# A change to a kernel

A Trainium2 kernel in Tile. Each change is traced through the code before it is run; then its result is given, and at the end why.

## The kernel

This version passes the check below.

~~~python
import math
from contextlib import ExitStack
import numpy as np
import concourse.bass as bass
import concourse.tile as tile
from concourse import mybir
from concourse.masks import make_identity
from concourse._compat import with_exitstack
F32 = mybir.dt.float32
BF16 = mybir.dt.bfloat16
I32 = mybir.dt.int32
AF = mybir.ActivationFunctionType
ALU = mybir.AluOpType
AX = mybir.AxisListType
PSUM = bass.MemoryType.PSUM
DRAM = bass.MemoryType.DRAM
P = 128
H, D = 16, 16
NG, HG = 4, 4
E = H * D
NE, TOP_K = 8, 2
FF = 1024
NBUCKET, MAX_DIST = 80, 200
CH = 512
NEAR = 2
EDGE = (NEAR + 1) * P - 1
STRIP = 2 * EDGE + 2
WIN = (2 * NEAR + 1) * P
FAR_ROW, SHIFT_ROW = D, D + 8
EPS = 1e-5
def bucket_of(rel):
    rel = np.asarray(rel, np.int32)
    nb = NBUCKET // 2
    exact = nb // 2
    dist = np.abs(rel)
    large = np.log(np.maximum(dist, 1).astype(np.float32) / np.float32(exact))
    large = large / np.float32(math.log(MAX_DIST / exact)) * np.float32(nb - exact)
    large = np.minimum((np.float32(exact) + large).astype(np.int32), nb - 1)
    return (rel > 0) * nb + np.where(dist < exact, dist, large)
def capacity(tokens):
    return max(int(1.25 * (tokens * TOP_K / NE)), 4)
def fallback_rows(tokens):
    return max(-(-(tokens - capacity(tokens)) // P) * P, P)
@with_exitstack
def tile_attention_moe(
    ctx: ExitStack,
    tc: tile.TileContext,
    x: bass.AP,
    wq: bass.AP,
    wk: bass.AP,
    wv: bass.AP,
    wo: bass.AP,
    bq: bass.AP,
    kcl: bass.AP,
    kcr: bass.AP,
    bv: bass.AP,
    gru_w: bass.AP,
    gru_b: bass.AP,
    gru_c: bass.AP,
    rel: bass.AP,
    wr: bass.AP,
    w1: bass.AP,
    b1: bass.AP,
    w2: bass.AP,
    b2: bass.AP,
    fw1: bass.AP,
    fw2: bass.AP,
    fb2: bass.AP,
    out: bass.AP,
):
    nc = tc.nc
    B, N, _ = x.shape
    T = B * N
    NI = N // P
    NCH = N // CH
    IPC = CH // P
    NK = E // P
    NF = FF // P
    CAP = capacity(T)
    assert CAP % P == 0 and N % CH == 0
    FB0 = NE * CAP
    ROWS = FB0 + fallback_rows(T)
    NT = T // P
    keep = ctx.enter_context(tc.tile_pool(name="keep", bufs=1))
    dram = ctx.enter_context(tc.tile_pool(name="dram", bufs=1, space=DRAM))
    x1d = dram.tile([T, E], F32, name="x1d")
    xd = dram.tile([ROWS, E], F32, name="xd")
    yd = dram.tile([ROWS, E], F32, name="yd")
    ident = keep.tile([P, P], F32, name="ident")
    make_identity(nc, ident)
    slot_i = [keep.tile([P, NT], I32, name=f"slot_i{k}") for k in range(TOP_K)]
    wgt = [keep.tile([P, NT], F32, name=f"wgt{k}") for k in range(TOP_K)]
    n_fell = keep.tile([P, 1], I32, name="n_fell")
    neghalf = keep.tile([P, NI], F32, name="neghalf")
    nc.vector.memset(neghalf, -0.5)
    def layernorm(ypool, ys, outs, tag):
        n = len(ys)
        mv = ypool.tile([P, n, 2], F32, tag=f"mv{tag}", name="mv")
        for t, y in enumerate(ys):
            st = ypool.tile([P, 6], F32, tag=f"st{tag}", name="st")
            nc.vector.bn_stats(st, y)
            nc.vector.bn_aggr(mv[:, t, :], st)
        rstd = ypool.tile([P, n], F32, tag=f"rstd{tag}", name="rstd")
        nc.vector.tensor_scalar(rstd, mv[:, :, 1], EPS, None, ALU.add)
        rs = ypool.tile([P, n], F32, tag=f"rs{tag}", name="rs")
        nc.gpsimd.tensor_tensor(rs, rstd, neghalf[:, :n], ALU.pow)
        for t, (y, o) in enumerate(zip(ys, outs)):
            nc.vector.tensor_scalar(
                o, y, mv[:, t, 0:1], rs[:, t : t + 1], ALU.subtract, ALU.mult
            )
    with ExitStack() as at:
        cst = at.enter_context(tc.tile_pool(name="cst", bufs=1))
        perb = at.enter_context(tc.tile_pool(name="perb", bufs=2))
        once = at.enter_context(tc.tile_pool(name="once", bufs=1))
        work = at.enter_context(tc.tile_pool(name="work", bufs=2))
        rt = at.enter_context(tc.tile_pool(name="rt", bufs=1))
        ps_s = at.enter_context(tc.tile_pool(name="ps_s", bufs=2, space=PSUM))
        ps_1 = at.enter_context(tc.tile_pool(name="ps_1", bufs=3, space=PSUM))
        ps_o = at.enter_context(tc.tile_pool(name="ps_o", bufs=1, space=PSUM))
        def bank(name):
            return ps_1.tile([P, CH], F32, tag="bank", name=name)
        def load_x(b):
            xt = perb.tile([P, NI, E], F32, tag="xt", name=f"xt{b}")
            nc.sync.dma_start(out=xt, in_=x[b].rearrange("(t p) e -> p t e", p=P))
            return xt
        xt_first = load_x(0)
        wq_sb = cst.tile([P, NK, NG * P], F32, name="wq_sb")
        wk_sb = cst.tile([P, NK, NG * P], F32, name="wk_sb")
        wv_sb = cst.tile([P, NK, E], F32, name="wv_sb")
        wo_sb = cst.tile([P, NG, E], F32, name="wo_sb")
        wr_sb = cst.tile([P, NK, NE], F32, name="wr_sb")
        for sb, src in ((wq_sb, wq), (wk_sb, wk), (wv_sb, wv), (wo_sb, wo), (wr_sb, wr)):
            nc.sync.dma_start(out=sb, in_=src.rearrange("(k p) m -> p k m", p=P))
        bq_sb = cst.tile([P, NG], F32, name="bq_sb")
        nc.sync.dma_start(out=bq_sb, in_=bq)
        kcl_sb = cst.tile([9, NG * P], F32, name="kcl_sb")
        nc.sync.dma_start(out=kcl_sb, in_=kcl)
        kcr_sb = cst.tile([9, N], F32, name="kcr_sb")
        nc.sync.dma_start(out=kcr_sb, in_=kcr)
        bv_sb = cst.tile([P, E], F32, name="bv_sb")
        nc.sync.dma_start(out=bv_sb, in_=bv.to_broadcast([P, E]))
        gc_sb = cst.tile([P, H], F32, name="gc_sb")
        nc.sync.dma_start(out=gc_sb, in_=gru_c.to_broadcast([P, H]))
        gb_ld = cst.tile([P, 2, 4], F32, name="gb_ld")
        nc.sync.dma_start(
            out=gb_ld.rearrange("p g o -> p (g o)"), in_=gru_b.to_broadcast([P, 8])
        )
        gw_ld = cst.tile([P, 2, 4], F32, name="gw_ld")
        nc.sync.dma_start(out=gw_ld.rearrange("p g o -> p (g o)"), in_=gru_w)
        scale = 1.0 / math.sqrt(D)
        nc.vector.tensor_scalar(wq_sb, wq_sb, scale, None, ALU.mult)
        nc.vector.tensor_scalar(bq_sb, bq_sb, scale, None, ALU.mult)
        gs = cst.tile([P, 2], F32, name="gs")
        nc.vector.tensor_reduce(gs, gw_ld, AX.X, ALU.add)
        gb = cst.tile([P, 2], F32, name="gb")
        nc.vector.tensor_reduce(gb, gb_ld, AX.X, ALU.add)
        wg = cst.tile([P, NK, H, 2], F32, name="wg")
        nc.vector.tensor_copy(
            wg.rearrange("p k h g -> p (k h) g"),
            gs.unsqueeze(1).to_broadcast([P, NK * H, 2]),
        )
        for base, sign in ((0, 1), (D - 1, -1)):
            nc.gpsimd.affine_select(
                out=wg, in_=wg, compare_op=ALU.is_ge, fill=0.0, base=base,
                pattern=[[sign * P, NK], [-sign * D, H], [0, 2]], channel_multiplier=sign,
            )
        anti = cst.tile([P, P], F32, name="anti")
        nc.gpsimd.memset(anti, 0.0)
        nc.gpsimd.affine_select(
            out=anti, in_=anti, compare_op=ALU.not_equal, fill=1.0, base=-(P - 1),
            pattern=[[1, P]], channel_multiplier=1,
        )
        ones = cst.tile([P, P], F32, name="ones")
        nc.gpsimd.memset(ones, 1.0)
        later = cst.tile([P, P], F32, name="later")
        nc.gpsimd.memset(later, -1.0)
        nc.gpsimd.affine_select(
            out=later, in_=later, compare_op=ALU.is_gt, fill=0.0, base=0,
            pattern=[[-1, P]], channel_multiplier=1,
        )
        sel = cst.tile([P, HG, 32], F32, name="sel")
        nc.gpsimd.memset(sel, 0.0)
        nc.gpsimd.affine_select(
            out=sel, in_=sel, compare_op=ALU.not_equal, fill=1.0, base=-D,
            pattern=[[-32, HG], [0, 32]], channel_multiplier=1,
        )
        rank = cst.tile([P, NE], F32, name="rank")
        nc.gpsimd.iota(
            rank, pattern=[[-1, NE]], base=NE, channel_multiplier=0,
            allow_small_or_imprecise_dtypes=True,
        )
        stripd = dram.tile([H, STRIP], F32, name="stripd")
        bias = cst.tile([P, H, WIN], F32, name="bias")
        emb = work.tile([NBUCKET, H], F32, tag="osb", name="emb")
        nc.sync.dma_start(out=emb, in_=rel)
        pe = bank("pe")
        nc.tensor.transpose(pe[:H, :NBUCKET], emb, ident[:NBUCKET, :NBUCKET])
        embT = work.tile([H, NBUCKET], F32, tag="qT", name="embT")
        nc.vector.tensor_copy(embT, pe[:H, :NBUCKET])
        strip = work.tile([H, STRIP], F32, tag="kT", name="strip")
        buckets = bucket_of(np.arange(STRIP) - EDGE)
        cuts = [0, *(np.flatnonzero(np.diff(buckets)) + 1), STRIP]
        for lo, hi in zip(cuts[:-1], cuts[1:]):
            bk = int(buckets[lo])
            nc.vector.tensor_copy(
                strip[:, int(lo) : int(hi)],
                embT[:, bk : bk + 1].to_broadcast([H, int(hi - lo)]),
            )
        nc.sync.dma_start(out=stripd, in_=strip)
        sd = stripd[:, :]
        nc.sync.dma_start(
            out=bias,
            in_=bass.AP(sd.tensor, sd.offset, [[1, P], [STRIP, H], [1, WIN]]),
        )
        far = bucket_of(np.arange(NEAR * P + 1, N))
        farn = bucket_of(-np.arange(NEAR * P + 1, N))
        assert len(set(far)) == 1 and len(set(farn)) == 1
        cfar = cst.tile([P, 2, H], F32, name="cfar")
        for s, bk in enumerate((int(farn[0]), int(far[0]))):
            nc.sync.dma_start(out=cfar[:, s, :], in_=rel[bk : bk + 1, :].to_broadcast([P, H]))
        farw = cst.tile([P, NI, H, NI], F32, name="farw")
        nc.gpsimd.memset(farw, 0.0)
        for i in range(NI):
            for s, (lo, hi) in enumerate(((0, i - NEAR), (i + NEAR + 1, NI))):
                if hi > lo:
                    nc.gpsimd.tensor_copy(
                        farw[:, i, :, lo:hi],
                        cfar[:, s, :].unsqueeze(2).to_broadcast([P, H, hi - lo]),
                    )
        a_rows = [cst.tile([P, IPC, HG, 32], F32, name=f"a_rows{i}") for i in range(2)]
        m_rows = [cst.tile([P, IPC, HG, 32], F32, name=f"m_rows{i}") for i in range(2)]
        for t in (*a_rows, *m_rows):
            nc.gpsimd.memset(t, 0.0)
        incl = [cst.tile([P, NE + 1, NI], F32, name=f"incl{i}") for i in range(2)]
        o_acc = ps_o.tile([P, CH], F32, name="o_acc")
        nc.vector.memset(o_acc, 0.0)
        zero = work.tile([P, 1, E], F32, tag="osb", name="zero")
        nc.gpsimd.memset(zero, 0.0)
        for rows in (xd, yd[FB0:ROWS, :]):
            per = rows.shape[0] // P
            spread = rows.rearrange("(p n) e -> p n e", p=P)
            for lo in range(0, per, 32):
                n = min(32, per - lo)
                nc.sync.dma_start(
                    out=spread[:, lo : lo + n, :], in_=zero.to_broadcast([P, n, E])
                )
        def prologue(b, xt):
            xT = once.tile([P, NK, N], F32, tag="xT", name=f"xT{b}")
            for k in range(NK):
                for c in range(NCH):
                    pt = bank("pt")
                    for i in range(IPC):
                        nc.tensor.transpose(
                            pt[:, i * P : (i + 1) * P],
                            xt[:, c * IPC + i, k * P : (k + 1) * P],
                            ident,
                        )
                    nc.scalar.copy(xT[:, k, c * CH : (c + 1) * CH], pt)
            pg = bank("pg")
            pgv = pg[:, : NI * 2 * H].rearrange("p (t m) -> p t m", t=NI)
            for t in range(NI):
                for k in range(NK):
                    nc.tensor.matmul(
                        pgv[:, t, :],
                        xT[:, k, t * P : (t + 1) * P],
                        wg[:, k].rearrange("p h g -> p (h g)"),
                        start=(k == 0),
                        stop=(k == NK - 1),
                    )
            z = work.tile([P, NI * H, 2], F32, tag="qT", name="z")
            nc.vector.tensor_tensor(
                z,
                pg[:, : NI * 2 * H].rearrange("p (m g) -> p m g", g=2),
                gb.unsqueeze(1).to_broadcast([P, NI * H, 2]),
                ALU.add,
            )
            nc.scalar.activation(z, z, AF.Tanh, scale=0.5)
            nc.vector.tensor_scalar(z, z, 0.5, 0.5, ALU.mult, ALU.add)
            g = rt.tile([P, NI, H], F32, tag="g", name="g", bufs=2)
            nc.vector.tensor_tensor(
                g,
                z[:, :, 1].rearrange("p (t h) -> p t h", t=NI),
                gc_sb.unsqueeze(1).to_broadcast([P, NI, H]),
                ALU.mult,
            )
            gf = g.rearrange("p t h -> p (t h)")
            nc.vector.scalar_tensor_tensor(gf, gf, 1.0, z[:, :, 0], ALU.subtract, ALU.mult)
            nc.vector.tensor_scalar(gf, gf, 2.0, None, ALU.add)
            pr = bank("pr")
            nc.tensor.matmul(pr[:, : NI * H], anti, gf, start=True, stop=True)
            grev = rt.tile([P, NI, H], F32, tag="grev", name="grev", bufs=2)
            nc.vector.tensor_copy(grev.rearrange("p t h -> p (t h)"), pr[:, : NI * H])
            v = perb.tile([P, NI, H, D + 1], F32, tag="v", name=f"v{b}")
            nc.gpsimd.memset(v[:, :, :, D : D + 1], 1.0)
            for j in range(0, NI, 2):
                pv = bank("pv")
                pvv = pv.rearrange("p (j e) -> p j e", j=2)
                for jj in range(2):
                    for k in range(NK):
                        nc.tensor.matmul(
                            pvv[:, jj, :],
                            xT[:, k, (j + jj) * P : (j + jj + 1) * P],
                            wv_sb[:, k, :],
                            start=(k == 0),
                            stop=(k == NK - 1),
                        )
                for jj in range(2):
                    nc.vector.tensor_tensor(
                        v[:, j + jj, :, 0:D],
                        pvv[:, jj, :].rearrange("p (h d) -> p h d", h=H),
                        bv_sb.rearrange("p (h d) -> p h d", h=H),
                        ALU.add,
                    )
            return xT, g, grev, v
        def attend(b, xT, g, grev, v):
            oT = once.tile([P, NG, N], F32, tag="oT", name=f"oT{b}")
            for hg in range(NG):
                hs = slice(hg * HG, (hg + 1) * HG)
                cols = slice(hg * P, (hg + 1) * P)
                kT = work.tile([P, N], F32, tag="kT", name=f"kT{b}_{hg}")
                for c in range(NCH):
                    cs = slice(c * CH, (c + 1) * CH)
                    pk = bank("pk")
                    for k in range(NK):
                        nc.tensor.matmul(
                            pk, wk_sb[:, k, cols], xT[:, k, cs], start=(k == 0), stop=False
                        )
                    nc.tensor.matmul(
                        pk, kcl_sb[:, cols], kcr_sb[:, cs], start=False, stop=True
                    )
                    nc.scalar.copy(kT[:, cs], pk)
                kb = work.tile([P, N], BF16, tag="kb", name=f"kb{b}_{hg}")
                nc.gpsimd.tensor_copy(kb, kT)
                biasb = work.tile([P, HG, WIN], BF16, tag="biasb", name=f"biasb{b}_{hg}")
                nc.gpsimd.tensor_copy(biasb, bias[:, hs, :])
                for c in range(NCH):
                    cs = slice(c * CH, (c + 1) * CH)
                    n = (b * NG + hg) * NCH + c
                    is_ = slice(c * IPC, (c + 1) * IPC)
                    dg = work.tile([P, IPC, HG, P], F32, tag="dg", name=f"dg{n}")
                    nc.gpsimd.tensor_tensor(
                        dg,
                        anti.unsqueeze(1).unsqueeze(1).to_broadcast([P, IPC, HG, P]),
                        grev[:, is_, hs].unsqueeze(3).to_broadcast([P, IPC, HG, P]),
                        ALU.mult,
                    )
                    dgb = work.tile([P, IPC, HG, P], BF16, tag="dgb", name=f"dgb{n}")
                    nc.gpsimd.tensor_copy(dgb, dg)
                    ar = a_rows[n % 2]
                    nc.vector.tensor_tensor(
                        ar[:, :, :, FAR_ROW : FAR_ROW + NI],
                        farw[:, is_, hs, :],
                        g[:, is_, hs].unsqueeze(3).to_broadcast([P, IPC, HG, NI]),
                        ALU.mult,
                    )
                    pq = bank("pq")
                    for k in range(NK):
                        nc.tensor.matmul(
                            pq, wq_sb[:, k, cols], xT[:, k, cs], start=(k == 0), stop=False
                        )
                    for i in range(IPC):
                        nc.tensor.matmul(
                            pq[:, i * P : (i + 1) * P],
                            ar[:, i].rearrange("p h m -> p (h m)"),
                            ident,
                            start=False,
                            stop=(i == IPC - 1),
                        )
                    qT = work.tile([P, CH], F32, tag="qT", name=f"qT{n}")
                    nc.scalar.activation(
                        qT, pq, AF.Identity, bias=bq_sb[:, hg : hg + 1], scale=1.0
                    )
                    qb = work.tile([P, CH], BF16, tag="qb", name=f"qb{n}")
                    nc.gpsimd.tensor_copy(qb, qT)
                    mh = work.tile([P, IPC, HG, NCH], F32, tag="mh", name=f"mh{n}")
                    for i in range(IPC):
                        qi = c * IPC + i
                        for hh in range(HG):
                            rows = slice(hh * 32, (hh + 1) * 32)
                            for kc in range(NCH):
                                lo = max(qi - NEAR, kc * IPC)
                                hi = min(qi + NEAR + 1, (kc + 1) * IPC)
                                pm = bank("pm")
                                nc.tensor.matmul(
                                    pm,
                                    qb[rows, i * P : (i + 1) * P],
                                    kb[rows, kc * CH : (kc + 1) * CH],
                                    start=True,
                                    stop=(hi <= lo),
                                )
                                if hi > lo:
                                    nc.tensor.matmul(
                                        pm[:, (lo - kc * IPC) * P : (hi - kc * IPC) * P],
                                        dgb[:, i, hh, :],
                                        biasb[
                                            :, hh,
                                            (lo - qi + NEAR) * P : (hi - qi + NEAR) * P,
                                        ],
                                        start=False,
                                        stop=True,
                                    )
                                nc.vector.tensor_reduce(
                                    mh[:, i, hh, kc : kc + 1], pm, AX.X, ALU.max
                                )
                    mr = m_rows[n % 2]
                    nc.vector.tensor_reduce(
                        mr[:, :, :, SHIFT_ROW], mh, AX.X, ALU.max, negate=True
                    )
                    pmr = bank("pmr")
                    for i in range(IPC):
                        nc.tensor.matmul(
                            pmr[:, i * P : (i + 1) * P],
                            mr[:, i].rearrange("p h m -> p (h m)"),
                            ident,
                            start=True,
                            stop=True,
                        )
                    nc.vector.tensor_tensor(qT, qT, pmr, ALU.add)
                    for j in range(NI):
                        lo = max(j - NEAR, c * IPC)
                        hi = min(j + NEAR + 1, (c + 1) * IPC)
                        for h0 in range(0, HG, 2):
                            sc = ps_s.tile([P, 2, CH], F32, tag="sc", name=f"sc{n}_{j}")
                            for hh in range(h0, h0 + 2):
                                rows = slice(hh * 32, (hh + 1) * 32)
                                nc.tensor.matmul(
                                    sc[:, hh - h0, :],
                                    kT[rows, j * P : (j + 1) * P],
                                    qT[rows, :],
                                    start=True,
                                    stop=(hi <= lo),
                                )
                            for hh in range(h0, h0 + 2):
                                for i in range(lo, hi):
                                    ii = i - c * IPC
                                    d = j - i + NEAR
                                    nc.tensor.matmul(
                                        sc[:, hh - h0, ii * P : (ii + 1) * P],
                                        bias[:, hg * HG + hh, d * P : (d + 1) * P],
                                        dg[:, ii, hh, :],
                                        start=False,
                                        stop=(i == hi - 1),
                                    )
                            pr_ = work.tile(
                                [P, 2, CH], F32, tag="pr", name=f"pr{n}_{j}"
                            )
                            nc.scalar.activation(pr_, sc, AF.Exp)
                            for hh in range(h0, h0 + 2):
                                nc.tensor.matmul(
                                    o_acc[hh * 32 : hh * 32 + D + 1, :],
                                    v[:, j, hg * HG + hh, :],
                                    pr_[:, hh - h0, :],
                                    start=(j == 0),
                                    stop=(j == NI - 1),
                                )
                    osb = work.tile([P, CH], F32, tag="osb", name=f"osb{n}")
                    nc.scalar.copy(osb, o_acc)
                    pb = bank("pb")
                    nc.tensor.matmul(
                        pb, sel.rearrange("p h m -> p (h m)"), osb, start=True, stop=True
                    )
                    rec = work.tile([P, CH], F32, tag="rec", name=f"rec{n}", bufs=1)
                    nc.vector.reciprocal(rec, pb)
                    nc.vector.tensor_tensor(oT[:, hg, cs], osb, rec, ALU.mult)
            return oT
        def epilogue(b, xt, oT):
            for t in range(NI):
                po = bank("po")
                for hg in range(NG):
                    nc.tensor.matmul(
                        po[:, :E],
                        oT[:, hg, t * P : (t + 1) * P],
                        wo_sb[:, hg, :],
                        start=(hg == 0),
                        stop=(hg == NG - 1),
                    )
                nc.vector.tensor_tensor(xt[:, t, :], xt[:, t, :], po[:, :E], ALU.add)
            rows = [xt[:, t, :] for t in range(NI)]
            layernorm(rt, rows, rows, "a")
            nc.sync.dma_start(
                out=x1d[b * N : (b + 1) * N, :].rearrange("(t p) e -> p t e", p=P), in_=xt
            )
            pl = ps_1.tile([P, NI, NE], F32, tag="bank", name="pl")
            for t in range(NI):
                px = bank("px")
                for k in range(NK):
                    nc.tensor.transpose(
                        px[:, k * P : (k + 1) * P], xt[:, t, k * P : (k + 1) * P], ident
                    )
                x1T = work.tile([P, NK, P], F32, tag="x1T", name=f"x1T{b}_{t}")
                nc.vector.tensor_copy(x1T.rearrange("p k t -> p (k t)"), px[:, : NK * P])
                for k in range(NK):
                    nc.tensor.matmul(
                        pl[:, t, :], x1T[:, k, :], wr_sb[:, k, :],
                        start=(k == 0), stop=(k == NK - 1),
                    )
            def small(tag, *shape):
                return rt.tile([P, *shape], F32, tag=tag, name=f"{tag}{b}")
            def over_e(a):
                return a.unsqueeze(2).to_broadcast([P, NI, NE])
            rank_b = rank.unsqueeze(1).to_broadcast([P, NI, NE])
            pp = small("pp", NI, NE)
            mx = small("mx", NI)
            nc.vector.tensor_reduce(mx, pl, AX.X, ALU.max)
            nc.vector.tensor_tensor(pp, pl, over_e(mx), ALU.subtract)
            nc.scalar.activation(pp, pp, AF.Exp)
            nc.vector.tensor_reduce(mx, pp, AX.X, ALU.add)
            nc.vector.reciprocal(mx, mx)
            nc.vector.tensor_tensor(pp, pp, over_e(mx), ALU.mult)
            oh, top = [], []
            for k in range(TOP_K):
                m = small(f"top{k}", NI)
                nc.vector.tensor_reduce(m, pp, AX.X, ALU.max)
                o = small(f"oh{k}", NI, NE)
                nc.vector.tensor_tensor(o, pp, over_e(m), ALU.is_equal)
                nc.vector.tensor_tensor(o, o, rank_b, ALU.mult)
                first = small(f"first{k}", NI)
                nc.vector.tensor_reduce(first, o, AX.X, ALU.max)
                nc.vector.tensor_tensor(o, rank_b, over_e(first), ALU.is_equal)
                if k + 1 < TOP_K:
                    nc.vector.scalar_tensor_tensor(pp, o, -2.0, pp, ALU.mult, ALU.add)
                oh.append(o)
                top.append(m)
            both = small("both", NI)
            nc.vector.tensor_tensor(both, top[0], top[1], ALU.add)
            nc.vector.tensor_scalar(both, both, 1e-9, None, ALU.max)
            nc.vector.reciprocal(both, both)
            match = small("match", NE, NI)
            nc.vector.tensor_tensor(
                match, oh[0].rearrange("p t e -> p e t"), oh[1].rearrange("p t e -> p e t"),
                ALU.add,
            )
            stay = small("stay", NI)
            nc.vector.memset(stay, 1.0)
            place = small("place", NI, NE)
            now, before = incl[b % 2], incl[(b + 1) % 2]
            def count(e, who):
                nc.vector.tensor_tensor_scan(
                    now[:, e, :], ones[:, :NI], who,
                    before[:, e, NI - 1 : NI] if b else 0.0,
                    ALU.mult, ALU.add,
                )
                pc = bank("pc")[:, :NI]
                nc.tensor.matmul(pc, ones, now[:, e, :], start=True, stop=False)
                nc.tensor.matmul(pc, later, who, start=False, stop=True)
                return pc
            for e in range(NE):
                who = small("who", NI)
                nc.vector.tensor_tensor(who, match[:, e, :], stay, ALU.mult)
                pc = count(e, who)
                nc.vector.tensor_scalar(
                    place[:, :, e], pc, float(e * CAP - 1), None, ALU.add
                )
                spill = small("spill", NI)
                nc.vector.scalar_tensor_tensor(
                    spill, pc, float(CAP), who, ALU.is_gt, ALU.mult
                )
                nc.vector.tensor_tensor(stay, stay, spill, ALU.subtract)
            fell = small("fell", NI)
            nc.vector.tensor_scalar(fell, stay, -1.0, 1.0, ALU.mult, ALU.add)
            pc = count(NE, fell)
            if b == B - 1:
                pf = bank("pf")[:, :1]
                nc.tensor.matmul(pf, ones, now[:, NE, NI - 1 : NI], start=True, stop=True)
                nc.vector.tensor_copy(n_fell, pf)
            fbrow = small("fbrow", NI)
            nc.vector.tensor_scalar(fbrow, pc, float(FB0 - 1), None, ALU.add)
            ts = slice(b * NI, (b + 1) * NI)
            for k in range(TOP_K):
                nc.vector.tensor_tensor(oh[k], oh[k], place, ALU.mult)
                s = small(f"s{k}", NI)
                nc.vector.tensor_reduce(s, oh[k], AX.X, ALU.add)
                diff = small(f"diff{k}", NI)
                nc.vector.tensor_tensor(diff, fbrow, s, ALU.subtract)
                nc.vector.tensor_tensor(diff, diff, fell, ALU.mult)
                nc.vector.tensor_tensor(s, s, diff, ALU.add)
                nc.vector.tensor_copy(slot_i[k][:, ts], s)
                nc.vector.tensor_tensor(top[k], top[k], both, ALU.mult)
                nc.vector.tensor_tensor(wgt[k][:, ts], top[k], stay, ALU.mult)
            nc.vector.tensor_tensor(wgt[0][:, ts], wgt[0][:, ts], fell, ALU.add)
            for t in range(NI):
                col = b * NI + t
                for k in range(TOP_K):
                    nc.gpsimd.indirect_dma_start(
                        out=xd[:, :],
                        out_offset=bass.IndirectOffsetOnAxis(
                            ap=slot_i[k][:, col : col + 1], axis=0
                        ),
                        in_=xt[:, t, :],
                        in_offset=None,
                    )
        xt = xt_first
        ready = prologue(0, xt)
        for b in range(B):
            following = load_x(b + 1) if b + 1 < B else None
            oT = attend(b, *ready)
            if following is not None:
                ready = prologue(b + 1, following)
            epilogue(b, xt, oT)
            xt = following
    with ExitStack() as ex:
        wpool = ex.enter_context(tc.tile_pool(name="wpool", bufs=2))
        tok = ex.enter_context(tc.tile_pool(name="tok", bufs=3))
        hid = ex.enter_context(tc.tile_pool(name="hid", bufs=2))
        ps_t = ex.enter_context(tc.tile_pool(name="ps_t", bufs=2, space=PSUM))
        ps_h = ex.enter_context(tc.tile_pool(name="ps_h", bufs=4, space=PSUM))
        ps_y = ex.enter_context(tc.tile_pool(name="ps_y", bufs=2, space=PSUM))
        b1_sb = wpool.tile([P, NE + 1, NF], F32, name="b1_sb", bufs=1)
        nc.sync.dma_start(out=b1_sb, in_=b1)
        def chunk(e, row, size, w1_sb, w2_sb, b2_sb):
            n = size // P
            xs = tok.tile([P, IPC, E], F32, tag="xs", name=f"xs{row}")
            nc.sync.dma_start(
                out=xs[:, :n, :],
                in_=xd[row : row + size, :].rearrange("(t p) e -> p t e", p=P),
            )
            xsT = hid.tile([P, NK, CH], F32, tag="xsT", name=f"xsT{row}")
            for k in range(NK):
                pt = ps_t.tile([P, CH], F32, tag="pt", name=f"pt{row}_{k}")
                for t in range(n):
                    nc.tensor.transpose(
                        pt[:, t * P : (t + 1) * P], xs[:, t, k * P : (k + 1) * P], ident
                    )
                nc.vector.tensor_copy(xsT[:, k, :size], pt[:, :size])
            hT = hid.tile([P, NF, CH], F32, tag="hT", name=f"hT{row}")
            for f in range(NF):
                ph = ps_h.tile([P, CH], F32, tag="ph", name=f"ph{row}_{f}")
                for k in range(NK):
                    nc.tensor.matmul(
                        ph[:, :size],
                        w1_sb[:, k, f * P : (f + 1) * P],
                        xsT[:, k, :size],
                        start=(k == 0),
                        stop=(k == NK - 1),
                    )
                nc.scalar.activation(
                    hT[:, f, :size], ph[:, :size], AF.Gelu, bias=b1_sb[:, e, f : f + 1],
                    scale=1.0,
                )
            ys = tok.tile([P, IPC, E], F32, tag="ys", name=f"ys{row}")
            for t in range(n):
                py = ps_y.tile([P, E], F32, tag="py", name=f"py{row}_{t}")
                for f in range(NF):
                    nc.tensor.matmul(
                        py,
                        hT[:, f, t * P : (t + 1) * P],
                        w2_sb[:, f, :],
                        start=(f == 0),
                        stop=(f == NF - 1),
                    )
                nc.vector.tensor_tensor(ys[:, t, :], py, b2_sb, ALU.add)
            nc.sync.dma_start(
                out=yd[row : row + size, :].rearrange("(t p) e -> p t e", p=P),
                in_=ys[:, :n, :],
            )
        def weights(e, s1, s2, sb):
            w1_sb = wpool.tile([P, NK, FF], F32, tag="w1", name=f"w1_{e}")
            w2_sb = wpool.tile([P, NF, E], F32, tag="w2", name=f"w2_{e}")
            b2_sb = wpool.tile([P, E], F32, tag="b2", name=f"b2_{e}")
            nc.scalar.dma_start(out=w1_sb, in_=s1.rearrange("(k p) f -> p k f", p=P))
            nc.scalar.dma_start(out=w2_sb, in_=s2.rearrange("(f p) e -> p f e", p=P))
            nc.scalar.dma_start(out=b2_sb, in_=sb.to_broadcast([P, E]))
            return w1_sb, w2_sb, b2_sb
        for e in range(NE):
            ws = weights(e, w1[e], w2[e], b2[e : e + 1, :])
            for row in range(e * CAP, (e + 1) * CAP, CH):
                chunk(e, row, min(CH, (e + 1) * CAP - row), *ws)
        fell_n = nc.values_load(n_fell[0:1, 0:1])
        with tc.If(fell_n > 0):
            ws = weights(NE, fw1, fw2, fb2)
            for row in range(FB0, ROWS, CH):
                if row == FB0:
                    chunk(NE, row, min(CH, ROWS - row), *ws)
                else:
                    with tc.If(fell_n > row - FB0):
                        chunk(NE, row, min(CH, ROWS - row), *ws)
    with ExitStack() as fi:
        big = fi.enter_context(tc.tile_pool(name="big", bufs=3))
        sm = fi.enter_context(tc.tile_pool(name="sm", bufs=4))
        of = out.rearrange("b n e -> (b n) e")
        for b in range(B):
            res = big.tile([P, NI, E], F32, tag="res", name=f"res{b}")
            rs_ = slice(b * N, (b + 1) * N)
            nc.sync.dma_start(out=res, in_=x1d[rs_, :].rearrange("(t p) e -> p t e", p=P))
            for t in range(NI):
                col = b * NI + t
                for k in range(TOP_K):
                    gy = sm.tile([P, E], F32, tag=f"gy{k}", name=f"gy{k}_{col}")
                    nc.gpsimd.indirect_dma_start(
                        out=gy,
                        out_offset=None,
                        in_=yd[:, :],
                        in_offset=bass.IndirectOffsetOnAxis(
                            ap=slot_i[k][:, col : col + 1], axis=0
                        ),
                    )
                    nc.vector.scalar_tensor_tensor(
                        res[:, t, :], gy, wgt[k][:, col : col + 1], res[:, t, :],
                        ALU.mult, ALU.add,
                    )
            rows = [res[:, t, :] for t in range(NI)]
            layernorm(sm, rows, rows, "f")
            nc.sync.dma_start(out=of[rs_, :].rearrange("(t p) e -> p t e", p=P), in_=res)
def laid_out(inputs):
    i = {k.split("_", 2)[2] if k.startswith("L0_") else k: np.asarray(v) for k, v in inputs.items()}
    def padded(wT):
        w = np.zeros((E, H, 32), wT.dtype)
        w[:, :, :D] = wT.reshape(E, H, D)
        return w.reshape(E, H * 32)
    n = i["hidden_states"].shape[1]
    bq = np.zeros((NG, HG, 32), i["bq"].dtype)
    bq[:, :, :D] = i["bq"].reshape(NG, HG, D)
    wo = np.zeros((H, 32, E), i["Wo"].dtype)
    wo[:, :D] = i["Wo"].T.reshape(H, D, E)
    wo[0, D] = i["bo"]
    kcl = np.zeros((9, H, 32), i["bk"].dtype)
    kcr = np.zeros((9, n), i["bk"].dtype)
    for r in range(n // P):
        kcl[r, :, FAR_ROW + r] = 1
        kcr[r, r * P : (r + 1) * P] = 1
    kcl[8, :, :D] = i["bk"].reshape(H, D)
    kcl[8, :, SHIFT_ROW] = 1
    kcr[8] = 1
    b1 = np.concatenate([i["b1"], i["fb1"][None]]).reshape(NE + 1, FF // P, P)
    laid = {
        "x": i["hidden_states"],
        "wq": padded(i["Wq"].T),
        "wk": padded(i["Wk"].T),
        "wv": i["Wv"].T,
        "wo": wo.reshape(H * 32, E),
        "bq": bq.reshape(NG, P).T,
        "kcl": kcl.reshape(9, H * 32),
        "kcr": kcr,
        "bv": i["bv"][None],
        "gru_w": np.tile(i["gru_W"].T, (P // D, 1)),
        "gru_b": i["gru_b"][None],
        "gru_c": i["gru_const"].reshape(1, H),
        "rel": i["rel_embed"],
        "wr": i["Wr"].T,
        "w1": i["W1"],
        "b1": b1.transpose(2, 0, 1),
        "w2": i["W2"],
        "b2": i["b2"],
        "fw1": i["fw1"],
        "fw2": i["fw2"],
        "fb2": i["fb2"][None],
    }
    return {f"in_{k}_dram": np.ascontiguousarray(v) for k, v in laid.items()}
def kernel(**inputs):
    import concourse.bacc as _bacc
    import concourse.tile as _tile
    from concourse.bass_utils import run_bass_kernel_spmd as _run
    nc = _bacc.Bacc("TRN2", target_bir_lowering=False, num_devices=1)
    arrays = laid_out(inputs)
    args = [
        nc.dram_tensor(name, a.shape, mybir.dt.from_np(a.dtype), kind="ExternalInput").ap()
        for name, a in arrays.items()
    ]
    shape = arrays["in_x_dram"].shape
    args.append(nc.dram_tensor("out_0_dram", shape, F32, kind="ExternalOutput").ap())
    with _tile.TileContext(nc) as tc:
        tile_attention_moe(tc, *args)
    r = _run(nc, [arrays], core_ids=[0])
    return r.results[0]["out_0_dram"]
~~~

## The check

Each version is built for the chip and then run in the instruction-level simulator with its race detector on. The run must end, and the outputs must be finite and agree with the reference within bounds. A version can fail by a data race, a semaphore race, a deadlock, NaN or inf, wrong values, a read of memory that it has not written, or a refusal by the build. The simulator fills memory that was never written with NaN and refuses most reads of bytes that still belong to an earlier tile. Tile gives a tile its slot at its first write; tiles of one tag take their slots in the order in which the code first writes them, while other ready work may be reordered; a deadlock over slots is found when the kernel is built. The race detector takes semaphore waits and drains, with what follows from them, as order. Queue order serves between TensorE's matmuls and transposes, except in the row-tile case below; on another engine it does not order a compute instruction's write after an earlier compute instruction's read, whatever the distance. It also counts as data races, when nothing orders them, two engines on one PSUM bank and 32-partition quadrant, reads included; two matmuls from different row tiles of one tiling mode into one bank and quadrant; and two Pool instructions in which different Q7 cores both read or both write the same 16 partitions, the cores being counted from each operand's start partition. A wait on an engine's compute instruction covers its earlier compute instructions. Most reads of SBUF or PSUM bytes last written under another tensor's name are refused, padding included.

## Change 1, to the kernel above

~~~diff
--- before.py
+++ after.py
@@ -28,6 +28,10 @@
 WIN = (2 * NEAR + 1) * P
 FAR_ROW, SHIFT_ROW = D, D + 8
 EPS = 1e-5
+META = 5
+M_TOK, M_PL, M_W = E, E + 1, E + 3
+FAR_AWAY = 1 << 20
+FULL, GRAN = 3, 256
 def bucket_of(rel):
     rel = np.asarray(rel, np.int32)
     nb = NBUCKET // 2
@@ -83,14 +87,12 @@
     NT = T // P
     keep = ctx.enter_context(tc.tile_pool(name="keep", bufs=1))
     dram = ctx.enter_context(tc.tile_pool(name="dram", bufs=1, space=DRAM))
-    x1d = dram.tile([T, E], F32, name="x1d")
-    xd = dram.tile([ROWS, E], F32, name="xd")
-    yd = dram.tile([ROWS, E], F32, name="yd")
+    xd = dram.tile([ROWS, E + META], F32, name="xd")
+    yd = dram.tile([FB0 + 1, E], F32, name="yd")
     ident = keep.tile([P, P], F32, name="ident")
     make_identity(nc, ident)
     slot_i = [keep.tile([P, NT], I32, name=f"slot_i{k}") for k in range(TOP_K)]
-    wgt = [keep.tile([P, NT], F32, name=f"wgt{k}") for k in range(TOP_K)]
-    n_fell = keep.tile([P, 1], I32, name="n_fell")
+    counts = keep.tile([P, NE + 1], I32, name="counts")
     neghalf = keep.tile([P, NI], F32, name="neghalf")
     nc.vector.memset(neghalf, -0.5)
     def layernorm(ypool, ys, outs, tag):
@@ -120,8 +122,10 @@
         def bank(name):
             return ps_1.tile([P, CH], F32, tag="bank", name=name)
         def load_x(b):
-            xt = perb.tile([P, NI, E], F32, tag="xt", name=f"xt{b}")
-            nc.sync.dma_start(out=xt, in_=x[b].rearrange("(t p) e -> p t e", p=P))
+            xt = perb.tile([P, NI, E + META], F32, tag="xt", name=f"xt{b}")
+            nc.sync.dma_start(
+                out=xt[:, :, :E], in_=x[b].rearrange("(t p) e -> p t e", p=P)
+            )
             return xt
         xt_first = load_x(0)
         wq_sb = cst.tile([P, NK, NG * P], F32, name="wq_sb")
@@ -234,16 +238,24 @@
         incl = [cst.tile([P, NE + 1, NI], F32, name=f"incl{i}") for i in range(2)]
         o_acc = ps_o.tile([P, CH], F32, name="o_acc")
         nc.vector.memset(o_acc, 0.0)
-        zero = work.tile([P, 1, E], F32, tag="osb", name="zero")
+        zero = cst.tile([P, 1, E + META], F32, name="zero")
         nc.gpsimd.memset(zero, 0.0)
-        for rows in (xd, yd[FB0:ROWS, :]):
-            per = rows.shape[0] // P
+        def clear(rows):
+            per, width = rows.shape[0] // P, rows.shape[1]
             spread = rows.rearrange("(p n) e -> p n e", p=P)
             for lo in range(0, per, 32):
                 n = min(32, per - lo)
                 nc.sync.dma_start(
-                    out=spread[:, lo : lo + n, :], in_=zero.to_broadcast([P, n, E])
+                    out=spread[:, lo : lo + n, :],
+                    in_=zero[:, :, :width].to_broadcast([P, n, width]),
                 )
+        clear(xd)
+        nc.sync.dma_start(out=yd[0:1, :], in_=zero[0:1, 0, :E])
+        number = cst.tile([P, NI], F32, name="number")
+        nc.gpsimd.iota(
+            number, pattern=[[P, NI]], base=0, channel_multiplier=1,
+            allow_small_or_imprecise_dtypes=True,
+        )
         def prologue(b, xt):
             xT = once.tile([P, NK, N], F32, tag="xT", name=f"xT{b}")
             for k in range(NK):
@@ -474,12 +486,9 @@
                         start=(hg == 0),
                         stop=(hg == NG - 1),
                     )
-                nc.vector.tensor_tensor(xt[:, t, :], xt[:, t, :], po[:, :E], ALU.add)
-            rows = [xt[:, t, :] for t in range(NI)]
+                nc.vector.tensor_tensor(xt[:, t, :E], xt[:, t, :E], po[:, :E], ALU.add)
+            rows = [xt[:, t, :E] for t in range(NI)]
             layernorm(rt, rows, rows, "a")
-            nc.sync.dma_start(
-                out=x1d[b * N : (b + 1) * N, :].rearrange("(t p) e -> p t e", p=P), in_=xt
-            )
             pl = ps_1.tile([P, NI, NE], F32, tag="bank", name="pl")
             for t in range(NI):
                 px = bank("px")
@@ -560,9 +569,9 @@
             nc.vector.tensor_scalar(fell, stay, -1.0, 1.0, ALU.mult, ALU.add)
             pc = count(NE, fell)
             if b == B - 1:
-                pf = bank("pf")[:, :1]
-                nc.tensor.matmul(pf, ones, now[:, NE, NI - 1 : NI], start=True, stop=True)
-                nc.vector.tensor_copy(n_fell, pf)
+                pf = bank("pf")[:, : NE + 1]
+                nc.tensor.matmul(pf, ones, now[:, :, NI - 1], start=True, stop=True)
+                nc.vector.tensor_copy(counts, pf)
             fbrow = small("fbrow", NI)
             nc.vector.tensor_scalar(fbrow, pc, float(FB0 - 1), None, ALU.add)
             ts = slice(b * NI, (b + 1) * NI)
@@ -575,9 +584,13 @@
                 nc.vector.tensor_tensor(diff, diff, fell, ALU.mult)
                 nc.vector.tensor_tensor(s, s, diff, ALU.add)
                 nc.vector.tensor_copy(slot_i[k][:, ts], s)
+                nc.vector.tensor_scalar(xt[:, :, M_PL + k], s, 1.0, None, ALU.add)
                 nc.vector.tensor_tensor(top[k], top[k], both, ALU.mult)
-                nc.vector.tensor_tensor(wgt[k][:, ts], top[k], stay, ALU.mult)
-            nc.vector.tensor_tensor(wgt[0][:, ts], wgt[0][:, ts], fell, ALU.add)
+                nc.vector.tensor_tensor(xt[:, :, M_W + k], top[k], stay, ALU.mult)
+            nc.vector.tensor_tensor(xt[:, :, M_W], xt[:, :, M_W], fell, ALU.add)
+            nc.vector.tensor_scalar(
+                xt[:, :, M_TOK], number, float(b * N), None, ALU.add
+            )
             for t in range(NI):
                 col = b * NI + t
                 for k in range(TOP_K):
@@ -594,6 +607,8 @@
         for b in range(B):
             following = load_x(b + 1) if b + 1 < B else None
             oT = attend(b, *ready)
+            if b == 0:
+                clear(yd[1:, :])
             if following is not None:
                 ready = prologue(b + 1, following)
             epilogue(b, xt, oT)
@@ -602,14 +617,21 @@
         wpool = ex.enter_context(tc.tile_pool(name="wpool", bufs=2))
         tok = ex.enter_context(tc.tile_pool(name="tok", bufs=3))
         hid = ex.enter_context(tc.tile_pool(name="hid", bufs=2))
+        sm = ex.enter_context(tc.tile_pool(name="sm", bufs=3))
         ps_t = ex.enter_context(tc.tile_pool(name="ps_t", bufs=2, space=PSUM))
         ps_h = ex.enter_context(tc.tile_pool(name="ps_h", bufs=4, space=PSUM))
         ps_y = ex.enter_context(tc.tile_pool(name="ps_y", bufs=2, space=PSUM))
         b1_sb = wpool.tile([P, NE + 1, NF], F32, name="b1_sb", bufs=1)
         nc.sync.dma_start(out=b1_sb, in_=b1)
+        place1 = wpool.tile([P, IPC], F32, name="place1", bufs=1)
+        nc.gpsimd.iota(
+            place1, pattern=[[P, IPC]], base=1, channel_multiplier=1,
+            allow_small_or_imprecise_dtypes=True,
+        )
+        of = out.rearrange("b n e -> (b n) e")
         def chunk(e, row, size, w1_sb, w2_sb, b2_sb):
             n = size // P
-            xs = tok.tile([P, IPC, E], F32, tag="xs", name=f"xs{row}")
+            xs = tok.tile([P, IPC, E + META], F32, tag="xs", name=f"xs{row}")
             nc.sync.dma_start(
                 out=xs[:, :n, :],
                 in_=xd[row : row + size, :].rearrange("(t p) e -> p t e", p=P),
@@ -622,6 +644,56 @@
                         pt[:, t * P : (t + 1) * P], xs[:, t, k * P : (k + 1) * P], ident
                     )
                 nc.vector.tensor_copy(xsT[:, k, :size], pt[:, :size])
+            def small(tag, dt=F32):
+                return sm.tile([P, IPC], dt, tag=tag, name=f"{tag}{row}")[:, :n]
+            ends = []
+            for k in range(TOP_K):
+                end = small(f"end{k}")
+                nc.vector.scalar_tensor_tensor(
+                    end, xs[:, :n, M_PL + k], float(row), place1[:, :n],
+                    ALU.subtract, ALU.is_equal,
+                )
+                if e < NE:
+                    nc.vector.scalar_tensor_tensor(
+                        end, xs[:, :n, M_PL + 1 - k], float(e * CAP), end,
+                        ALU.is_le, ALU.mult,
+                    )
+                ends.append(end)
+            end = ends[0]
+            if e < NE:
+                end = small("end")
+                nc.vector.tensor_tensor(end, ends[0], ends[1], ALU.add)
+            dst = small("dst")
+            nc.vector.scalar_tensor_tensor(
+                dst, end, -float(FAR_AWAY), xs[:, :n, M_TOK], ALU.mult, ALU.add
+            )
+            nc.vector.tensor_scalar(dst, dst, float(FAR_AWAY), None, ALU.add)
+            dst_i = small("dst_i", I32)
+            nc.vector.tensor_copy(dst_i, dst)
+            if e < NE:
+                def pick(tag, a, b_):
+                    t0, t1 = small(tag), small(tag + "t")
+                    nc.vector.tensor_tensor(t0, ends[0], a, ALU.mult)
+                    nc.vector.tensor_tensor(t1, ends[1], b_, ALU.mult)
+                    nc.vector.tensor_tensor(t0, t0, t1, ALU.add)
+                    return t0
+                oth = pick("oth", xs[:, :n, M_PL + 1], xs[:, :n, M_PL])
+                oth_i = small("oth_i", I32)
+                nc.vector.tensor_copy(oth_i, oth)
+                w_oth = pick("w_oth", xs[:, :n, M_W + 1], xs[:, :n, M_W])
+                w_own = pick("w_own", xs[:, :n, M_W], xs[:, :n, M_W + 1])
+                for t in range(n):
+                    gy = sm.tile([P, E], F32, tag="gy", name=f"gy{row}_{t}", bufs=4)
+                    nc.gpsimd.indirect_dma_start(
+                        out=gy,
+                        out_offset=None,
+                        in_=yd[:, :],
+                        in_offset=bass.IndirectOffsetOnAxis(ap=oth_i[:, t : t + 1], axis=0),
+                    )
+                    nc.vector.scalar_tensor_tensor(
+                        xs[:, t, :E], gy, w_oth[:, t : t + 1], xs[:, t, :E],
+                        ALU.mult, ALU.add,
+                    )
             hT = hid.tile([P, NF, CH], F32, tag="hT", name=f"hT{row}")
             for f in range(NF):
                 ph = ps_h.tile([P, CH], F32, tag="ph", name=f"ph{row}_{f}")
@@ -649,10 +721,30 @@
                         stop=(f == NF - 1),
                     )
                 nc.vector.tensor_tensor(ys[:, t, :], py, b2_sb, ALU.add)
-            nc.sync.dma_start(
-                out=yd[row : row + size, :].rearrange("(t p) e -> p t e", p=P),
-                in_=ys[:, :n, :],
-            )
+                if e < NE:
+                    nc.vector.scalar_tensor_tensor(
+                        xs[:, t, :E], ys[:, t, :], w_own[:, t : t + 1], xs[:, t, :E],
+                        ALU.mult, ALU.add,
+                    )
+                else:
+                    nc.vector.tensor_tensor(xs[:, t, :E], ys[:, t, :], xs[:, t, :E], ALU.add)
+            if e < NE - 1:
+                nc.sync.dma_start(
+                    out=yd[row + 1 : row + 1 + size, :].rearrange("(t p) e -> p t e", p=P),
+                    in_=ys[:, :n, :],
+                )
+            rows = [xs[:, t, :E] for t in range(n)]
+            ends_ = [ys[:, t, :] for t in range(n)]
+            layernorm(sm, rows, ends_, "f")
+            for t in range(n):
+                nc.gpsimd.indirect_dma_start(
+                    out=of,
+                    out_offset=bass.IndirectOffsetOnAxis(ap=dst_i[:, t : t + 1], axis=0),
+                    in_=ys[:, t, :],
+                    in_offset=None,
+                    bounds_check=T - 1,
+                    oob_is_err=False,
+                )
         def weights(e, s1, s2, sb):
             w1_sb = wpool.tile([P, NK, FF], F32, tag="w1", name=f"w1_{e}")
             w2_sb = wpool.tile([P, NF, E], F32, tag="w2", name=f"w2_{e}")
@@ -661,46 +753,24 @@
             nc.scalar.dma_start(out=w2_sb, in_=s2.rearrange("(f p) e -> p f e", p=P))
             nc.scalar.dma_start(out=b2_sb, in_=sb.to_broadcast([P, E]))
             return w1_sb, w2_sb, b2_sb
-        for e in range(NE):
-            ws = weights(e, w1[e], w2[e], b2[e : e + 1, :])
-            for row in range(e * CAP, (e + 1) * CAP, CH):
-                chunk(e, row, min(CH, (e + 1) * CAP - row), *ws)
-        fell_n = nc.values_load(n_fell[0:1, 0:1])
-        with tc.If(fell_n > 0):
-            ws = weights(NE, fw1, fw2, fb2)
-            for row in range(FB0, ROWS, CH):
-                if row == FB0:
-                    chunk(NE, row, min(CH, ROWS - row), *ws)
-                else:
-                    with tc.If(fell_n > row - FB0):
-                        chunk(NE, row, min(CH, ROWS - row), *ws)
-    with ExitStack() as fi:
-        big = fi.enter_context(tc.tile_pool(name="big", bufs=3))
-        sm = fi.enter_context(tc.tile_pool(name="sm", bufs=4))
-        of = out.rearrange("b n e -> (b n) e")
-        for b in range(B):
-            res = big.tile([P, NI, E], F32, tag="res", name=f"res{b}")
-            rs_ = slice(b * N, (b + 1) * N)
-            nc.sync.dma_start(out=res, in_=x1d[rs_, :].rearrange("(t p) e -> p t e", p=P))
-            for t in range(NI):
-                col = b * NI + t
-                for k in range(TOP_K):
-                    gy = sm.tile([P, E], F32, tag=f"gy{k}", name=f"gy{k}_{col}")
-                    nc.gpsimd.indirect_dma_start(
-                        out=gy,
-                        out_offset=None,
-                        in_=yd[:, :],
-                        in_offset=bass.IndirectOffsetOnAxis(
-                            ap=slot_i[k][:, col : col + 1], axis=0
-                        ),
-                    )
-                    nc.vector.scalar_tensor_tensor(
-                        res[:, t, :], gy, wgt[k][:, col : col + 1], res[:, t, :],
-                        ALU.mult, ALU.add,
-                    )
-            rows = [res[:, t, :] for t in range(NI)]
-            layernorm(sm, rows, rows, "f")
-            nc.sync.dma_start(out=of[rs_, :].rearrange("(t p) e -> p t e", p=P), in_=res)
+        def expert_weights(e):
+            if e < NE:
+                return weights(e, w1[e], w2[e], b2[e : e + 1, :])
+            return weights(NE, fw1, fw2, fb2)
+        ws = expert_weights(0)
+        for e in range(NE + 1):
+            count = nc.values_load(counts[0:1, e : e + 1])
+            lo, hi = (e * CAP, (e + 1) * CAP) if e < NE else (FB0, ROWS)
+            row, ahead = lo, None
+            while row < hi:
+                big = row - lo < FULL * CH if e < NE else row > lo
+                size = min(CH if big else GRAN, hi - row)
+                with tc.If(count > row - lo):
+                    chunk(e, row, size, *ws)
+                row += size
+                if ahead is None and e < NE:
+                    ahead = expert_weights(e + 1)
+            ws = ahead
 def laid_out(inputs):
     i = {k.split("_", 2)[2] if k.startswith("L0_") else k: np.asarray(v) for k, v in inputs.items()}
     def padded(wT):
~~~

### Trace

1. The hunks in order.
   - Constants: META=5, M_TOK=256, M_PL=257, M_W=259, FAR_AWAY=2^20, FULL, GRAN.
   - DRAM and keep: `x1d` goes, `xd` is 261 wide, `yd` has FB0+1 rows, `wgt` and `n_fell` go, `counts` comes.
   - `load_x`: `xt` gets 5 extra columns per token.
   - `zero` moves from tag `osb` to `cst`; `clear`, a write of `yd[0:1]`, and `number` are added.
   - Epilogue: `:E` slices, five meta columns, counts matmul of width 9.
   - Main loop: `clear(yd[1:, :])` after the first `attend`.
   - `chunk`: pool `sm`, `place1`, end flags, gather from `yd`, layernorm, bounded scatter into `of`.
   - Driver: one `values_load` per expert, every chunk in an If, weights fetched one expert ahead; the final pass goes.

2. Sizes. `FAR_ROW + NI` must not pass `SHIFT_ROW`, so N is at most 1024 (NI=8, NCH=2). B is not printed. FULL*CH=1536 suggests CAP=2560, hence T=8192, B=8, NT=64. Other B values change the trip counts and the sizes that follow from T.

3. Does phase 1 still fit SBUF? Bytes per partition at N=1024, B=8:
   - `cst`: wq, wk, wo 12288; wv 2048; wr, bq 80; kcl 2048; kcr 4096; bv 1024; gc, gb_ld, gw_ld, gs, gb 144; wg 256; anti, ones, later, sel 2048; rank 32; bias 40960; cfar 128; farw 4096; a_rows, m_rows 8192; incl 576; zero 1044; number 32. Sum 79092.
   - `perb`: 2*(8*261*4 + 8704) = 2*(8352+8704) = 34112.
   - `once`: 8192+16384 = 24576.
   - `work`: 2*(osb 2048, qT 2048, kT 4096, kb 2048, biasb 5120, dg 8192, dgb 4096, qb 1024, mh 128, pr 4096, x1T 1024) = 2*33920 = 67840, plus rec 2048 = 69888.
   - `rt`: g and grev 2048, layernorm 152, smalls 1760 = 3960.
   - `keep`: 512+512+36+32 = 1092.
   - Total 212720. Rounding each tile to 32 bytes adds about 112, giving about 212832. The Trainium skill's SBUF page puts the usable part near 208 KiB, 212992 bytes. Almost nothing remains; B=4 leaves about 256 bytes more. It fits, narrowly. Any small constant that the builder reserves is not printed.

4. Phase 2 space: `wpool` about 34 KiB, `tok` 3*(4176+4096), `hid` 2*(4096+16384), `sm` a few KiB with 4 `gy` of 1024. That is far below the limit. PSUM stays 2+4+2 banks.

5. Are all 261 columns of `xt` written before the scatter reads `in_=xt[:, t, :]`? `:E` comes from the load and layernorm. 257 and 258 come from `M_PL + k`, 259 and 260 from `M_W + k`, 256 from `M_TOK`. All are emitted above the scatter loop. The transposes read only columns under 256. The buffer is complete.

6. `clear(xd)`: width 261 and `zero[:, :, :width]` broadcast on its middle dimension of 1. `yd[1:, :]` has FB0=8*CAP rows, divisible by 128. Row 0 is written from `zero[0:1, 0, :E]`, both sides [1,256]. Hence every `yd` row is finite before phase 2, and Tile tracks these DRAM tiles for order.

7. Counts: `now[:, :, NI - 1]` is [P, 9] with step 8 elements, and each `now[:, e, :]` was filled by `count(e, ...)`, index 8 by `count(NE, fell)`. Ones times that gives totals over all batches. Output [128,9] fits `pf`. A kept token's position is at most the total, so `count > row - lo` holds for its chunk.

8. End flags. `place` plus one is held, so a row at block offset q in chunk `row` has M_PL+k = row+q+1, and `place1` = t*128+p+1 = q+1. The test `(M_PL - row) == place1` picks the own copy. The second test is other+1 <= e*CAP. An other copy in the last slot of expert e-1 has value exactly e*CAP, so it passes; one in a later expert is larger, so it fails. For e=0 every real other value is at least 1, so none ends. The top-2 experts differ, so exactly one copy ends.

9. Do empty rows or spilled tokens disturb this? An empty row gives 0-row, never positive, so no match. A spilled token has both slots replaced by `fbrow`, so its earlier expert row stays zero. In the fallback only `ends[0]` is used, with M_PL = row+q+1, so it ends once. Its expert weights are not needed, and `ys + xs` matches weights 1 and 0.

10. `dst` = -2^20*end + token, then +2^20: token when end is 1, at least 2^20 otherwise. All are exact in fp32. With `bounds_check=T - 1, oob_is_err=False` the others are dropped; 2^20 rows of 1024 bytes stay under 2^31. In-range indices are unique, so the DMA page's duplicate-index hazard is absent.

11. Gather: `oth` is other slot + 1, matching `yd[row + 1 : ...]`; for non-ends it is 0, the zero row. Rows come only from experts below e, which wrote them under `if e < NE - 1`, so expert 7's missing write costs nothing: the fallback does not gather. Weights: `w_oth` swaps and `w_own` does not, as required.

12. Does adding into `xs` spoil the FFN input? The transposes of `xs` are emitted earlier, and Tile orders the VectorE write after those reads. `ys` is rewritten by layernorm after the `yd` DMA was traced, again a write after read that Tile waits for. Zero rows give variance 0, and (0+1e-5)^-0.5 is finite.

13. Operand legality: the added VectorE ops have at most one PSUM input. `py` is used only with `b2_sb`. GpSimd gets iota and memset into SBUF; `pow` still runs on SBUF tiles.

14. Driver, CAP=2560: sizes 512 at 0, 512, 1024, then 256 at 1536, 1792, 2048, 2304, ending at 2560. Fallback 5632 rows: 256, ten of 512, 256. All are multiples of 128. `ahead` is traced after the first If. Weights of e+1 take the slot of e-1, whose chunks all precede, so two slots make no cycle. Tiles made inside an If are used only there.

15. Removed block: the `x1d` store and read vanish together, and nothing else reads `x1d`. `out` is now written only by the scatters, each token once, so all rows are covered. Whether Tile orders successive scatters into `out` is unseen, but their written rows are disjoint.

16. Weighing: no wrong index, missing write or unordered pair was found. The riskiest access is the scatter into `of`, closed by the one-end rule of step 8 and the bounds check. The remaining doubt is SBUF in phase 1, very near the limit. The forecast is a pass.

Verdict before the run: it passes the check (chance of passing: 77 in 100).

### Result

The version passed the check. It also gave the right result on a Trainium2 chip.

## Why change 1 passed

A near version read memory that it had not written, or went out of bounds:

~~~text
RuntimeError: Attempt to read data for sbuf tensor xt0_96 (id: 11) accessed memory that's partially uninitialized
~~~

From that version to this one:

~~~diff
--- before.py
+++ after.py
@@ -29,5 +29,5 @@
 FAR_ROW, SHIFT_ROW = D, D + 8
 EPS = 1e-5
-META = 8
+META = 5
 M_TOK, M_PL, M_W = E, E + 1, E + 3
 FAR_AWAY = 1 << 20
@@ -239,17 +239,20 @@
         o_acc = ps_o.tile([P, CH], F32, name="o_acc")
         nc.vector.memset(o_acc, 0.0)
-        zero = work.tile([P, 1, E + META], F32, tag="osb", name="zero")
+        zero = cst.tile([P, 1, E + META], F32, name="zero")
         nc.gpsimd.memset(zero, 0.0)
-        per = ROWS // P
-        spread = xd[:, :].rearrange("(p n) e -> p n e", p=P)
-        for lo in range(0, per, 32):
-            n = min(32, per - lo)
-            nc.sync.dma_start(
-                out=spread[:, lo : lo + n, :], in_=zero.to_broadcast([P, n, E + META])
-            )
+        def clear(rows):
+            per, width = rows.shape[0] // P, rows.shape[1]
+            spread = rows.rearrange("(p n) e -> p n e", p=P)
+            for lo in range(0, per, 32):
+                n = min(32, per - lo)
+                nc.sync.dma_start(
+                    out=spread[:, lo : lo + n, :],
+                    in_=zero[:, :, :width].to_broadcast([P, n, width]),
+                )
+        clear(xd)
         nc.sync.dma_start(out=yd[0:1, :], in_=zero[0:1, 0, :E])
         number = cst.tile([P, NI], F32, name="number")
         nc.gpsimd.iota(
-            number, pattern=[[P, NI]], base=FAR_AWAY, channel_multiplier=1,
+            number, pattern=[[P, NI]], base=0, channel_multiplier=1,
             allow_small_or_imprecise_dtypes=True,
         )
@@ -605,4 +608,6 @@
             following = load_x(b + 1) if b + 1 < B else None
             oT = attend(b, *ready)
+            if b == 0:
+                clear(yd[1:, :])
             if following is not None:
                 ready = prologue(b + 1, following)
@@ -663,7 +668,5 @@
                 dst, end, -float(FAR_AWAY), xs[:, :n, M_TOK], ALU.mult, ALU.add
             )
-            nc.vector.scalar_tensor_tensor(
-                dst, dst, 0.0, dst, ALU.is_equal, ALU.add
-            ) if False else None
+            nc.vector.tensor_scalar(dst, dst, float(FAR_AWAY), None, ALU.add)
             dst_i = small("dst_i", I32)
             nc.vector.tensor_copy(dst_i, dst)
~~~

The easiest place to break is the row payload: `in_=xt[:, t, :]` sends every column of `xt`, while `load_x` now fills only `xt[:, :, :E]`. With `META = 5` the row is 261 columns. Layernorm rewrites 0 to 255, `M_TOK` fills 256, `M_PL + k` fills 257 and 258, and `M_W + k` fills 259 and 260. All five writes come before the scatter loop, so the read is complete.

The near version had `META = 8`, a 264-column row with the same five writes. Columns 261 to 263 were never written. Its message names `xt0_96` and calls the read "partially uninitialized". It does not name the instruction; the likely reader is the `xd` scatter, because the transposes and layernorm stop at column `E`. The rule, that most reads of memory never written are refused, comes from the check and the message. In the kernel before the change `xt` was exactly `E` wide and loaded whole, which protected the same scatter.

Downstream, `clear` fills `yd[1:, :]` and row 0 is written separately, so gathers find written rows. Exactly one copy of each token gets an in-range `dst`, and the others exceed `bounds_check=T - 1`. The near version on a chip was not run.

The trace in hindsight. The forecast was right. Step 5 decided it: it lists the writers of columns 256 to 260 against the full-width scatter, on the tile that the near version's message names. Step 12 is too broad on one point: in the expert chunks an empty row stays zero, because `w_own` and `w_oth` are 0, but in the fallback `ys` is added without a weight, so an empty row becomes the FFN's output for a zero input and its variance need not be 0. Its `dst` is still out of range, so nothing of it reaches `out`. The phase 1 sum recounts to 212720 bytes, plus 112 of padding, or 212832 against about 208 KiB. Step 2 guessed B, N and CAP from printed constants, and steps 3 and 14 use those guesses. The pass settles the doubt about room in SBUF, and the chip run gave the right result with the scatters into `out`. Step 16 ranked that scatter as the riskiest access, ahead of the payload width that the near version got wrong.

To carry over. When a tile is widened to carry extra columns and its load is narrowed to a slice, match the declared width column by column with the writers before any full-width read or DMA of it.
